# A change to a kernel

A Trainium2 kernel in raw Bass. Each change is traced through the code before it is run; then its result is given, and at the end why.

## The inputs

From the reference program:

~~~python
kernel_name = 'mk_seq_postln_d1_jaxref_r8_e2594e'
_drawn_inputs = setup_inputs
def setup_inputs(seed: int=0):
    np.random.seed(seed)
    _w = jnp.asarray
    def _L0_attn_setup():
        import jax, jax.numpy as jnp
        import numpy as np
        D = 128
        H = 16
        DH = D // H
        B, N = (4, 128)
        key = jax.random.key(seed)
        k0, k1, k2 = jax.random.split(key, 3)
        x = jax.random.normal(k0, (B, N, D), jnp.float32)
        Wkqv = jax.random.normal(k1, (H, D, 2 * D + DH), jnp.float32) * 0.02
        bkqv = jnp.zeros((H, 2 * D + DH), jnp.float32)
        Wp = jax.random.normal(k2, (D, D), jnp.float32) * 0.02
        bp = jnp.zeros((D,), jnp.float32)
        return {'x': x, 'Wkqv': Wkqv, 'bkqv': bkqv, 'Wp': Wp, 'bp': bp}
    _L0_attn_in = _L0_attn_setup()
    def _L0_ffn_setup():
        import jax, jax.numpy as jnp
        import numpy as np
        B, S, D, E, H, K = (4, 256, 128, 8, 512, 2)
        EPS = 1e-06
        def _ln(x, scale, bias):
            m = jnp.mean(x, axis=-1, keepdims=True)
            v = jnp.mean(jnp.square(x - m), axis=-1, keepdims=True)
            return (x - m) * jax.lax.rsqrt(v + EPS) * scale + bias
        key = jax.random.key(seed)
        ks = jax.random.split(key, 4)
        s1 = 1.0 / np.sqrt(D)
        s2 = 1.0 / np.sqrt(H)
        return {'x': jax.random.normal(ks[0], (B, S, D), jnp.float32), 'router_ln_scale': jnp.ones((D,), jnp.float32), 'router_ln_bias': jnp.zeros((D,), jnp.float32), 'router_w': jax.random.normal(ks[1], (E, D), jnp.float32) * s1, 'router_b': jnp.zeros((E,), jnp.float32), 'expert_ln_scale': jnp.ones((E, D), jnp.float32), 'expert_ln_bias': jnp.zeros((E, D), jnp.float32), 'w1': jax.random.normal(ks[2], (E, H, D), jnp.float32) * s1, 'b1': jnp.zeros((E, H), jnp.float32), 'w2': jax.random.normal(ks[3], (E, D, H), jnp.float32) * s2, 'b2': jnp.zeros((E, D), jnp.float32)}
    _L0_ffn_in = _L0_ffn_setup()
    _d = {'L0_attn_x': _L0_attn_in['x'], 'L0_attn_Wkqv': _L0_attn_in['Wkqv'], 'L0_attn_bkqv': _L0_attn_in['bkqv'], 'L0_attn_Wp': _L0_attn_in['Wp'], 'L0_attn_bp': _L0_attn_in['bp'], 'L0_ffn_router_ln_scale': _L0_ffn_in['router_ln_scale'], 'L0_ffn_router_ln_bias': _L0_ffn_in['router_ln_bias'], 'L0_ffn_router_w': _L0_ffn_in['router_w'], 'L0_ffn_router_b': _L0_ffn_in['router_b'], 'L0_ffn_expert_ln_scale': _L0_ffn_in['expert_ln_scale'], 'L0_ffn_expert_ln_bias': _L0_ffn_in['expert_ln_bias'], 'L0_ffn_w1': _L0_ffn_in['w1'], 'L0_ffn_b1': _L0_ffn_in['b1'], 'L0_ffn_w2': _L0_ffn_in['w2'], 'L0_ffn_b2': _L0_ffn_in['b2']}
    _x0 = _d['L0_attn_x']
    _d['L0_attn_x'] = jax.random.normal(jax.random.fold_in(jax.random.key(seed), 1), (4, 512, 128), dtype=_x0.dtype)
    del _x0
    return _d
def setup_inputs(seed=0):
    import zlib
    import numpy as np
    out = dict(_drawn_inputs(seed))
    spreads = {'L0_attn_bkqv': (0.0, 0.1),
     'L0_attn_bp': (0.0, 0.1),
     'L0_ffn_router_ln_scale': (1.0, 0.2),
     'L0_ffn_router_ln_bias': (0.0, 0.1),
     'L0_ffn_router_b': (0.0, 0.1),
     'L0_ffn_expert_ln_scale': (1.0, 0.2),
     'L0_ffn_expert_ln_bias': (0.0, 0.1),
     'L0_ffn_b1': (0.0, 0.1),
     'L0_ffn_b2': (0.0, 0.1)}
    factors = {'L0_attn_Wkqv': 2.936}
    for name, (base, spread) in spreads.items():
        noise = np.random.default_rng([zlib.crc32(name.encode()), seed]).standard_normal(out[name].shape)
        drawn = base * np.exp(spread * noise) if base else spread * noise
        out[name] = jnp.asarray(drawn.astype(out[name].dtype))
    for name, factor in factors.items():
        out[name] = (out[name] * factor).astype(out[name].dtype)
    return out
~~~

## The kernel

This version passes the check below. Parts that the changes do not touch are left out, as marked.

~~~python
from contextlib import ExitStack
import numpy as np
import concourse.bass as bass
from concourse import mybir
B, N, D = 4, 512, 128
H, DH = 16, 8
E, HID = 8, 512
P = 128
JT = N // P
NT = B * JT
T = B * N
HC = HID // P
G = H * B
# ... lines 14 to 18 left out
VC = H * DH + H
EPS_LN, EPS_MOE = 1e-5, 1e-6
MASKED = -1e30
# ... lines 22 to 33 stand in the diff
    def at(self, lag):
        return Step(self.rounds, self.r - lag)
# ... lines 36 to 48 left out
    def half(self):
        return self.rounds + self.r // (2 * B)
    @property
    def parity(self):
        return (self.r // B) % 2
FIRST_STEP, LOOP_STEP, LAST_STEP = -2, 6, G + 3
def attention_steps(eng, emit, after=lambda k: None):
# ... lines 56 to 58 left out
    rounds = G // 8 - 1
# ... lines 60 to 62 left out
    for r in range(LOOP_STEP, LAST_STEP - 8 * rounds + 1):
        emit(Step(rounds, r))
        after(8 * rounds + r)
def wait(eng, sem, value):
# ... lines 67 to 73 stand in the diff
    gates_dram = nc.dram_tensor("gates_by_expert", [E, T], f32, kind="Internal").ap()
    ctx = ExitStack()
    early = ExitStack()
    with ctx:
        def sb(name, shape, dt, stack=ctx):
            return stack.enter_context(nc.sbuf_tensor(name, shape, dt))
        def sem(name):
            return ctx.enter_context(nc.semaphore(name))
        ident = sb("ident", [P, P], f32)
        ident16 = sb("ident16", [P, P], bf16)
        future = sb("future", [P, P], bf16)
        ones = sb("ones", [P, P], f32)
# ... lines 86 to 90 left out
        xs = sb("xs", [P, NT, D], f32)
# ... lines 92 to 106 stand in the diff
        w1_lb_sum = sb("w1_lb_sum", [P, HC], f32)
        b1_s = [sb(f"b1_s{p}", [P, HC], f32) for p in range(2)]
        saT = sb("saT", [P, 2, N], f32)
        x_pre = sb("x_pre", [P, B, JT, D], f32)
# ... lines 111 to 126 left out
        m_all = sb("m_all", [P, H, 2, D], f32r, early)
        v_all = sb("v_all", [P, H, NT, VS], bf16, early)
        s_all = sb("s_all", [P, H, 1 + NT], f32, early)
# ... lines 130 to 137 left out
        o_inv = sb("o_inv", [P, 4, JT], f32, early)
# ... lines 139 to 149 stand in the diff
        p32 = sb("p32", [P, NP, SC], f32, early)
        p_hi = sb("p_hi", [P, NP, SC], f16, early)
        p_lo = sb("p_lo", [P, NP, SC], f16, early)
        t_s = [sb("t_hi", [P, 4, N], f32r, early), sb("t_lo", [P, 4, N], f32r, early)]
# ... lines 154 to 162 left out
        bank = [ctx.enter_context(nc.psum_tensor(f"bank{i}", [P, 512], f32)) for i in range(2)]
        ps_rows = ctx.enter_context(nc.psum_tensor("ps_rows", [P, 3, 512], f32))
        ps_sT = ctx.enter_context(nc.psum_tensor("ps_sT", [P, 3, 512], f32))
        ps_t, ps_o = bank
# ... lines 167 to 176 stand in the diff
        s_sdve = sem("setup_bank_read_by_vector")
# ... lines 178 to 182 left out
        s_xbp = sem("x_plus_bp_ready")
        s_vcw = sem("vc_weights_ready")
        s_v32 = sem("v32_ready")
        s_rw = sem("router_weights_ready")
# ... lines 187 to 192 left out
        s_sT, s_exp, s_mask = sem("scoresT_ready"), sem("exp_ready"), sem("mask_ready")
# ... lines 194 to 207 stand in the diff
        s_mv = [sem(f"moments{b}_ready") for b in range(B)]
        s_rstd_z = [sem(f"rstd_of_both_norms{b}_ready") for b in range(B)]
# ... lines 210 to 212 left out
        s_pairs = sem("logits_compared")
# ... lines 214 to 225 stand in the diff
        s_h, s_g, s_hhi, s_hlo = sem("hidden_in_bank"), sem("gelu_ready"), sem("h_hi_ready"), sem("h_lo_ready")
        s_used, s_yg, s_acc = sem("hidden_units_used"), sem("y_gated"), sem("acc_ready")
        s_fT, s_fmv, s_frstd = sem("moe_out_in_bank"), sem("final_moments"), sem("final_rstd")
# ... lines 229 to 240 stand in the diff
        AFTER_POOL = {66: ["R0"], 67: ["R1", "R2"]}
# ... lines 242 to 254 left out
        class Unit:
            def __init__(self, rounds, r):
                self.rounds, self.r = rounds, r
            def ahead(self, n):
                return Unit(self.rounds, self.r + n)
# ... lines 260 to 266 left out
            def expert(self):
                return self.rounds * 2 + self.r // UNITS
            @property
            def parity(self):
                return (self.r // UNITS) % 2
            @property
            def half(self):
                return self.rounds + self.r // (2 * UNITS)
            @property
            def tile(self):
                return (self.r // HC) % B
            @property
            def chunk(self):
                return self.r % HC
# ... lines 281 to 287 stand in the diff
            for r in range(2 * UNITS):
                emit(Unit(0, r))
            rounds = E // 2 - 1
            with eng.Fori(1, rounds) as i:
# ... lines 292 to 299 left out
        def has_next(unit, n=1):
            return not isinstance(unit.rounds, int) or unit.expert + n < E
        def is_first(unit):
            return isinstance(unit.rounds, int) and unit.expert == 0
        def bank_of(name):
            if name[0] == "C":
                return banks[4 + int(name[1])]
            return mid_bank[mid_order.index(name) % 2]
        def tiles_of(bk):
# ... lines 309 to 330 stand in the diff
                h = rounds * 2 + hh
                p = hh % 2
                first = isinstance(rounds, int)
                if first:
                    sp.wait_ge(s_sact, act_done(J_B))
                    sp.wait_ge(s_sdve, dve_done(J_B - 1))
                else:
                    sp.wait_ge(s_t, h * 4 - 4)
# ... lines 339 to 345 left out
            def head_values(rounds, hh):
# ... lines 347 to 352 left out
                sp.dma_start(v_cur[p][:], v_all[:, h, :, :]).then_inc(s_v[p], 16)
# ... lines 354 to 357 left out
            with sp.Fori(1, H // 2) as i:
                for hh in range(2):
                    head(i, hh)
# ... lines 361 to 368 stand in the diff
                t0 = b * N
                sp.wait_ge(s_gTs, b + 1)
                sp.dma_start(gates_dram[:, t0:t0 + N], gatesT[:, t0:t0 + N]).then_inc(s_gdram[b], 16)
                sp.wait_ge(s_gdram[b], 16)
                for e, s_gb_e in enumerate((s_gb0, s_gb1)):
                    sp.dma_start(gate_b[e][:, t0:t0 + N], gates_dram[e, t0:t0 + N].unsqueeze(0).to_broadcast([P, N])).then_inc(s_gb_e[b], 16)
            def next_loads(unit):
                if unit.r % UNITS == 0 and has_next(unit) and not is_first(unit):
                    e = unit.expert + 1
# ... lines 378 to 385 stand in the diff
                sp.wait_ge(s_fin, b + 1)
                sp.dma_start(out[b].rearrange("(j p) d -> p j d", p=P), x_out[:, b % 2, :, :]).then_inc(s_out[b], 16)
            for b in range(B):
                sp.wait_ge(s_out[b], 16)
        @block.gpsimd
        def _(pool):
            done = [0]
            def link(ins):
                done[0] += 1
                ins.then_inc(s_pchain, 1)
                pool.wait_ge(s_pchain, done[0])
# ... lines 397 to 409 left out
            pool.affine_select(out=order[:], in_=order[:], compare_op=ALU.is_ge, fill=0.0, base=-1,
                               pattern=[[1, E], [-1, E]], channel_multiplier=0).then_inc(s_const, 1)
            ident_b = ident[:].unsqueeze(1).to_broadcast([P, JT, P])
            v4 = v32[:].rearrange("p t (h e) -> p h t e", h=H)
            def subtract_v1():
                pool.wait_ge(s_v1, 1)
                for h0 in range(0, H, 4):
                    hs = slice(h0, h0 + 4)
# ... lines 418 to 426 stand in the diff
                if s.real:
                    pool.wait_ge(s_exp, s.g + 1)
                    pool.sem_inc(s_seen, 1)
                    for at in (0, 7 * P):
# ... lines 431 to 450 left out
            def heads_output(k):
                s = k.at(4)
                if s.real:
# ... lines 454 to 459 left out
                    dst = sa_all[:, s.b * JT:(s.b + 1) * JT, :].rearrange("p j (h e) -> p j h e", h=H)[:, :, s.head, :]
# ... lines 461 to 476 left out
            def choose_experts(b):
                pool.wait_ge(s_pairs, b + 1)
                wait(pool, s_gate, b - 1)
                lg, half = logits[:, b % 2], half_kept[:, b % 2]
# ... lines 481 to 498 left out
            def gate_first_expert(b):
# ... lines 500 to 502 left out
                pool.tensor_tensor(tokens, tokens, gate_b[0][:, b * N:(b + 1) * N], ALU.mult).then_inc(s_acc, 1)
# ... lines 504 to 506 left out
            def full_step(k):
# ... lines 508 to 519 stand in the diff
            attention_steps(pool, full_step, after)
            def unit_step(unit):
# ... lines 522 to 524 left out
                if unit.r % UNITS == 2 and has_next(unit):
                    nxt = unit.ahead(UNITS)
                    bias_product(nxt.expert, nxt.half, nxt.parity)
                if unit.chunk == HC - 1 and not is_first(unit):
# ... lines 529 to 531 left out
                    wait(pool, s_acc, n)
                    pool.tensor_tensor(acc[:, tokens], acc[:, tokens], y_g[:, unit.tile % 2, :], ALU.add).then_inc(s_acc, 1)
            expert_units(pool, unit_step)
            for name in END_POOL:
                do(name)
# ... lines 537 to 563 stand in the diff
            def step(k):
                s = k.at(1)
                if s.real:
                    act.wait_ge(s_sT, s.g + 1)
                    wait(act, s_lo, s.g - NP + 1)
# ... lines 569 to 576 left out
                if s.real:
                    if s.b == 0:
                        act.wait_ge(s_s[s.parity], 16 * s.half + 16)
                    act.wait_ge(s_t, s.g + 1)
                    wait(act, s_sT, s.g - 3)
                    act.activation(t_s[0][:, s.r % 4, :], ps_t[:], ACT.Identity, bias=s_cur[s.parity][:, 0:1]).then_inc(s_thi, 1)
                s = k.at(1)
                if s.real:
# ... lines 585 to 593 stand in the diff
                act.activation(saT[:, b % 2, :], bank_of(f"A{b}"), ACT.Copy).then_inc(s_saT, 1)
            def z_hi(b):
                act.wait_ge(s_zT, b + 1)
                act.activation(xt[0][:, b * N:(b + 1) * N], bank_of(f"G{b}"), ACT.Copy).then_inc(s_zhi, 1)
# ... lines 598 to 600 left out
            def copy_gatesT(b):
                act.wait_ge(s_gT, b + 1)
                act.activation(gatesT[:, b * N:(b + 1) * N], bank_of(f"M{b}")[0:E, :], ACT.Copy).then_inc(s_gTs, 1)
            mid = {"A": copy_saT, "G": z_hi, "L": tanh_of_margins, "M": copy_gatesT}
# ... lines 605 to 612 stand in the diff
                if k == 0:
# ... lines 614 to 618 left out
            def unit_step(unit):
                work_between(unit, UNIT_ACT, {}, do)
                v = unit.ahead(W2_LAG)
                if v.real:
                    act.wait_ge(s_h, v.u + 1)
                    if v.r % UNITS == 0:
                        act.wait_ge(s_b1, v.expert + 1)
                    wait(act, s_used, v.u - NH + 1)
                    act.activation(h32[:, v.r % NH, :], hid_bank_of(v), ACT.Gelu,
                                   bias=b1_s[v.parity][:, v.chunk:v.chunk + 1]).then_inc(s_g, 1)
                    act.wait_ge(s_g, v.u + 1)
# ... lines 630 to 636 stand in the diff
            done = [0]
            def link(ins):
                done[0] += 1
                ins.then_inc(s_vchain, 1)
                dve.wait_ge(s_vchain, done[0])
# ... lines 642 to 688 stand in the diff
                    dve.wait_ge(s_rowsc, s.g + 1)
                    wait(dve, s_diag, s.g - 3)
                    for j in range(JT):
                        bk, at = R_AT[j]
# ... lines 693 to 761 left out
            mid = {"C": residual, "Z": experts_norm, "G": z_lo, "J": compare_logits, "L": gates_of_kept,
# ... lines 763 to 780 stand in the diff
                dve.wait_ge(s_lbs, e + 1)
                b1c = cols[:, C_B1:C_B1 + E * HC].rearrange("p (e c) -> p e c", e=E)[:, e, :]
                dve.tensor_tensor(b1_s[p][:], w1_lb_sum[:], b1c, ALU.add).then_inc(s_b1, 1)
# ... lines 784 to 798 stand in the diff
            def unit_step(unit):
                work_between(unit, UNIT_DVE, LAST_DVE, do)
                v = unit.ahead(W2_LAG)
                if v.real:
                    dve.wait_ge(s_hhi, v.u + 1)
                    dve.tensor_tensor(h_lo[:, v.r % NH, :], h32[:, v.r % NH, :], h_hi[:, v.r % NH, :].bitcast(f32),
                                      ALU.subtract).then_inc(s_hlo, 1)
                if unit.r < 0:
                    return
                if has_next(unit):
# ... lines 809 to 815 stand in the diff
                    dve.wait_ge(s_used, (n + 1) * HC)
                    if is_first(unit):
                        dve.tensor_scalar(acc[:, tokens], y_bank[unit.tile % 2], cols[:, C_B2:C_B2 + 1], None, ALU.add).then_inc(s_yg, 1)
# ... lines 819 to 821 left out
                    elif unit.tile == 0:
                        dve.wait_ge(s_gb[unit.parity], 16 * unit.half)
# ... lines 824 to 832 left out
        def _(pe):
            def three(dst, lhs, rhs, start=True, stop=True):
                pe.matmul(dst, lhs[0], rhs[0], start=start, stop=False)
                pe.matmul(dst, lhs[0], rhs[1], start=False, stop=False)
                return pe.matmul(dst, lhs[1], rhs[0], start=False, stop=stop)
            pe.wait_ge(s_const, 1)
            for n in range(JOBS):
                if n >= 8:
# ... lines 841 to 899 stand in the diff
                    pe.wait_ge(s_thi, s.g + 1)
                    wait(pe, s_max, s.g)
                    for j in range(JT):
                        bk, at = R_AT[j]
                        dst = ps_rows[:, bk, at:at + (j + 1) * P]
# ... lines 905 to 908 left out
                if s.real:
# ... lines 910 to 913 left out
                    for j in range(JT):
                        for m in range(j + 1):
                            at = T_AT[m] + (j - m) * P
# ... lines 917 to 977 left out
            def mid(name):
# ... lines 979 to 989 left out
                else:
                    pe.wait_ge(s_max, G)
                stage[name[0]](int(name[1]), bank_of(name))
# ... lines 993 to 1007 stand in the diff
                        pe.wait_ge(s_w1s, v.expert + 1)
                    if is_first(v) and v.chunk == 0:
                        pe.wait_ge(s_zlo, v.tile + 1)
                    wait(pe, s_g, v.u - PH + 1)
                    c, t0 = v.chunk, v.tile * N
                    three(hid_bank_of(v), [w[:, c * P:(c + 1) * P] for w in w1_s[v.parity]], [w[:, t0:t0 + N] for w in xt]).then_inc(s_h, 1)
                if unit.r < 0:
                    return
                if unit.r % UNITS == 0:
                    pe.wait_ge(s_w2s, unit.expert + 1)
                pe.wait_ge(s_hlo, unit.u + 1)
                n = unit.expert * B + unit.tile
                if unit.chunk == 0:
                    wait(pe, s_yg, n - 1)
# ... lines 1022 to 1036 stand in the diff
    from concourse import mybir as _mybir
# ... lines 1038 to 1045 stand in the diff
    post_ln_layer(nc, *args)
    r = _run(nc, [arrays], core_ids=[0])
    return r.results[0]["out"]
~~~

## The check

Each version is built for the chip and then run in the instruction-level simulator with its race detector on. The run must end, and the outputs must be finite and agree with the reference within bounds. A version can fail by a data race, a semaphore race, a deadlock, NaN or inf, wrong values, a read of memory that it has not written, or a refusal by the build. The simulator fills memory that was never written with NaN and refuses most reads of bytes that still belong to an earlier tile. The race detector takes semaphore waits and drains, with what follows from them, as order. Queue order serves between TensorE's matmuls and transposes, except in the row-tile case below; on another engine it does not order a compute instruction's write after an earlier compute instruction's read, whatever the distance. It also counts as data races, when nothing orders them, two engines on one PSUM bank and 32-partition quadrant, reads included; two matmuls from different row tiles of one tiling mode into one bank and quadrant; and two Pool instructions in which different Q7 cores both read or both write the same 16 partitions, the cores being counted from each operand's start partition. A wait on an engine's compute instruction covers its earlier compute instructions. Most reads of SBUF or PSUM bytes last written under another tensor's name are refused, padding included.

## Change 1, to the kernel above

~~~diff
--- before.py
+++ after.py
@@ -22,12 +22,14 @@
 P_SCALE = float(np.log(64.0))
 T_AT = {0: 0, 1: 4 * P, 3: 7 * P, 2: 8 * P}
 R_AT = {3: (0, 0), 2: (1, 0), 0: (1, 3 * P), 1: (2, 0)}
-C_BK, C_BQ, C_LS, C_LB, C_B2 = 0, H, 2 * H, 2 * H + E, 2 * H + 2 * E
+C_BK, C_BQ, C_LS, C_B2 = 0, H, 2 * H, 2 * H + E
 C_B1 = C_B2 + E
-C_RLS = C_B1 + E * HC
-C_RLB = C_RLS + 1
-C_RW = C_RLB + 1
+C_RLB = C_B1 + E * HC
+C_RLS = C_RLB + 1
+C_RW = C_RLS + 1
 C_ALL = C_RW + E
+R_BV, R_BP, R_RB = 0, H * DH, H * DH + D
+R_ALL = R_RB + E
 class Step:
     def __init__(self, rounds, r):
         self.rounds, self.r = rounds, r
@@ -67,7 +69,7 @@
     if isinstance(value, int) and value <= 0:
         return
     eng.wait_ge(sem, value)
-def post_ln_layer(nc, x, wkqv, bkqv, wp, bp, rls, rlb, rw, rb, els, elb, w1, b1, w2, b2, out):
+def post_ln_layer(nc, x, xT_in, wkT_in, wqT_in, wv_in, wp_in, columns, rows, elb, w1, w1T_in, w2T_in, out):
     f32, f32r = mybir.dt.float32, mybir.dt.float32r
     bf16, f16 = mybir.dt.bfloat16, mybir.dt.float16
     ACT, ALU, AX = mybir.ActivationFunctionType, mybir.AluOpType, mybir.AxisListType
@@ -92,15 +94,16 @@
         xt = [sb("xt_hi", [P, T], f32r), sb("xt_lo", [P, T], f32r)]
         cols = sb("cols", [P, C_ALL], f32)
         rw_s = sb("rw_s", [P, E], f32)
-        rwf = sb("rwf", [P, E], f32)
         rbias = sb("rbias", [P, E], f32)
         rlb_b = sb("rlb_b", [P, P], f32)
-        vc_bias = sb("vc_bias", [P, VC + D], f32)
+        row_bias = sb("row_bias", [P, R_ALL], f32)
+        c_bias = sb("c_bias", [P, H], f32)
         wp_s = sb("wp_s", [D, D], f32)
         lb_b = sb("lb_b", [P, E, D], f32)
         sa_all = sb("sa_all", [P, NT, D], f32)
-        w1_raw = [sb(f"w1_raw{p}", [P, HC, D], f32) for p in range(2)]
-        w2_raw = [sb(f"w2_raw{p}", [D, HID], f32) for p in range(2)]
+        w1_rows = [sb(f"w1_rows{p}", [P, HC, D], f32) for p in range(2)]
+        w1_raw = [sb(f"w1_raw{p}", [D, HID], f32) for p in range(2)]
+        w2_raw = [sb(f"w2_raw{p}", [P, HC, D], f32) for p in range(2)]
         w1_s = [[sb(f"w1_{n}{p}", [D, HID], f32r) for n in ("hi", "lo")] for p in range(2)]
         w2_s = [[sb(f"w2_{n}{p}", [P, HC, D], f32r) for n in ("hi", "lo")] for p in range(2)]
         w1_lb = sb("w1_lb", [P, HC, D], f32)
@@ -139,11 +142,9 @@
         o_sum = sb("o_sum", [P, 2, JT, DH], f32, early)
         setup = ExitStack()
         v32 = sb("v32", [P, NT, H * DH], f32, setup)
-        w_raw = sb("w_raw", [D, H, 2 * D + DH], f32, setup)
         wkT = sb("wkT", [D, H, D + 1], f32, setup)
         wqT = sb("wqT", [D, H, D], f32, setup)
-        rows = sb("rows", [C_ALL, P], f32, setup)
-        row1 = sb("row1", [1, H * DH + D + E], f32, setup)
+        x_T = sb("x_T", [P, T], f32, setup)
         bias_prod = sb("bias_prod", [P, H], f32, setup)
         vc32 = sb("vc32", [P, VC], f32, setup)
         setup.close()
@@ -167,10 +168,14 @@
         banks = [ps_t[:, :], ps_o[:, :]] + [ps_rows[:, i, :] for i in range(3)] + [ps_sT[:, i, :] for i in range(3)]
         sT = ps_sT[:].rearrange("p a n -> p (a n)")[:, 0:SC]
         s_const = sem("const_ready")
-        s_rows_in = sem("small_rows_loaded")
-        s_x_in = [sem(f"x{b}_loaded") for b in range(B)]
+        s_cols_in = sem("columns_loaded")
+        s_rows_in = sem("rows_loaded")
+        s_x_in = sem("x_loaded")
+        s_xT_in = [sem(f"xT{b}_loaded") for b in range(B)]
+        s_xhi, s_xlo = sem("xT_hi_ready"), sem("xT_lo_ready")
         s_w_in = [sem(f"w{i}_loaded") for i in range(4)]
-        s_misc_in = sem("row_biases_loaded")
+        s_wv_in = sem("wv_loaded")
+        s_lb_in = sem("expert_biases_loaded")
         s_wp_in = sem("wp_loaded")
         s_fill = sem("setup_bank_filled")
         s_sact = sem("setup_bank_read_by_scalar")
@@ -194,14 +199,13 @@
         s_seen = sem("exp_seen_by_pool")
         s_hi, s_lo, s_pv, s_o = sem("p_hi_ready"), sem("p_lo_ready"), sem("pv_ready"), sem("o_saved")
         block = ctx.enter_context(nc.Block())
-        J_X, J_W, J_R, J_M, J_B, J_V = 0, 4, 12, 13, 21, 22
+        J_B, J_V = H // 2, H // 2 + 1
         JOBS = J_V + NT // 2
-        act_reads = [n < J_V and not (J_W <= n < J_R and (n - J_W) % 2) for n in range(JOBS)]
-        dve_reads = [not (J_W <= n < J_R and (n - J_W) % 2 == 0) for n in range(JOBS)]
+        X_SPLIT = (5, 6, 7, 8)
         def act_done(n):
-            return sum(act_reads[:n + 1])
+            return min(n + 1, J_V)
         def dve_done(n):
-            return sum(dve_reads[:n + 1])
+            return n + 1
         s_inv, s_osum, s_sa = sem("o_inverse_ready"), sem("o_sum_steps"), sem("sa_ready")
         s_saT_ps, s_saT = sem("saT_in_bank"), sem("saT_ready")
         s_att, s_xpre = sem("attention_out_in_bank"), sem("x_pre_ready")
@@ -214,12 +218,12 @@
         s_margin, s_tanh = sem("margins_ready"), sem("tanh_ready")
         s_gate, s_gT, s_gTs = sem("gates_ready"), sem("gatesT_in_bank"), sem("gatesT_ready")
         s_gdram = [sem(f"gates{b}_in_dram") for b in range(B)]
+        s_w1r_in = [sem(f"w1_rows_loaded{p}") for p in range(2)]
         s_w1_in = [sem(f"w1_loaded{p}") for p in range(2)]
         s_w2_in = [sem(f"w2_loaded{p}") for p in range(2)]
         s_gb0 = [sem(f"first_gates_broadcast{b}") for b in range(B)]
         s_gb1 = [sem(f"second_gates_broadcast{b}") for b in range(B)]
         s_gb = [sem(f"gates_broadcast{p}") for p in range(2)]
-        s_wT = sem("expert_weightsT_in_banks")
         s_w1s, s_w2hi, s_w2s = sem("w1_split"), sem("w2_hi_ready"), sem("w2_split")
         s_w1h = sem("w1_hi_ready")
         s_lb, s_lbs, s_b1 = sem("w1_lb_ready"), sem("w1_lb_summed"), sem("b1_ready")
@@ -229,12 +233,10 @@
         s_fin = sem("final_ready")
         s_out = [sem(f"out{b}_stored") for b in range(B)]
         UNITS = B * HC
-        PH = 2
-        hid_bank = banks[0:2]
+        PH = 4
+        hid_bank = banks[0:2] + banks[4:6]
         mid_bank = banks[2:4]
-        w_bank = banks[4:6]
         y_bank = banks[6:8]
-        setup_w_bank = banks[6:8]
         AFTER_PE = {64: ["A0"], 65: ["C0", "A1"], 66: ["C1", "A2", "C2"], 67: ["A3", "C3"]}
         AFTER_ACT = {64: ["A0"], 65: ["A1"], 66: ["A2"], 67: ["A3"]}
         AFTER_DVE = {66: ["C0"], 67: ["C1", "Z0", "C2"]}
@@ -281,7 +283,7 @@
         def hid_bank_of(unit):
             return hid_bank[unit.r % PH]
         W2_LAG = 3
-        PREP_PE, PREP_W1HI, PREP_W1LO, PREP_W2HI, PREP_W2LO, PREP_B1 = 3, 4, 5, 5, 6, 7
+        PREP_W1HI, PREP_W1LO, PREP_W2HI, PREP_W2LO, PREP_B1 = 4, 5, 5, 6, 8
         def expert_units(eng, emit):
             for r in range(-W2_LAG, 0):
                 emit(Unit(0, r))
@@ -309,22 +311,22 @@
             return bk.rearrange("p (j n) -> p j n", j=JT)
         @block.sync
         def _(sp):
-            for b in range(B):
-                sp.dma_start(xs[:, b * JT:(b + 1) * JT, :], x[b].rearrange("(j p) d -> p j d", p=P)).then_inc(s_x_in[b], 16)
-            for dst, src in ((rows[C_BK:C_BK + H], bkqv[:, 0:D]), (rows[C_BQ:C_BQ + H], bkqv[:, D:2 * D]),
-                             (rows[C_LS:C_LS + E], els), (rows[C_LB:C_LB + E], elb), (rows[C_B2:C_B2 + E], b2),
-                             (rows[C_B1:C_B1 + E * HC], b1.rearrange("e (c h) -> (e c) h", c=HC)),
-                             (rows[C_RLS:C_RLS + 1], rls.unsqueeze(0)), (rows[C_RLB:C_RLB + 1], rlb.unsqueeze(0)),
-                             (rows[C_RW:C_RW + E], rw)):
-                sp.dma_start(dst, src).then_inc(s_rows_in, 16)
-            sp.dma_start(row1[:, 0:H * DH].rearrange("p (h e) -> p h e", h=H), bkqv[:, 2 * D:].unsqueeze(0)).then_inc(s_misc_in, 16)
-            sp.dma_start(row1[:, H * DH:H * DH + D], bp.unsqueeze(0)).then_inc(s_misc_in, 16)
-            sp.dma_start(row1[:, H * DH + D:], rb.unsqueeze(0)).then_inc(s_misc_in, 16)
-            sp.dma_start(wp_s[:], wp).then_inc(s_wp_in, 16)
-            sp.dma_start(lb_b[:], elb.unsqueeze(0).to_broadcast([P, E, D])).then_inc(s_misc_in, 16)
+            sp.dma_start(cols[:], columns).then_inc(s_cols_in, 16)
+            for i in range(4):
+                sp.dma_start(wkT[:, 4 * i:4 * i + 4, :], wkT_in[:, 4 * i:4 * i + 4, :]).then_inc(s_w_in[i], 16)
+            sp.dma_start(vc32[:, 0:H * DH], wv_in).then_inc(s_wv_in, 16)
+            sp.dma_start(row_bias[:], rows.unsqueeze(0).to_broadcast([P, R_ALL])).then_inc(s_rows_in, 16)
+            sp.dma_start(xs[:], x.rearrange("b (j p) d -> p (b j) d", p=P)).then_inc(s_x_in, 16)
+            sp.dma_start(wp_s[:], wp_in).then_inc(s_wp_in, 16)
+            sp.dma_start(lb_b[:], elb.unsqueeze(0).to_broadcast([P, E, D])).then_inc(s_lb_in, 16)
             def load_weights(e, p):
-                sp.dma_start(w1_raw[p][:], w1[e].rearrange("(c h) d -> h c d", c=HC)).then_inc(s_w1_in[p], 16)
-                sp.dma_start(w2_raw[p][:], w2[e]).then_inc(s_w2_in[p], 16)
+                sp.dma_start(w1_raw[p][:], w1T_in[e]).then_inc(s_w1_in[p], 16)
+                sp.dma_start(w2_raw[p][:], w2T_in[e].rearrange("(c h) d -> h c d", c=HC)).then_inc(s_w2_in[p], 16)
+                sp.dma_start(w1_rows[p][:], w1[e].rearrange("(c h) d -> h c d", c=HC)).then_inc(s_w1r_in[p], 16)
+            def raw_weights_used(n):
+                sp.wait_ge(s_w1s, n)
+                sp.wait_ge(s_w2s, n)
+                sp.wait_ge(s_lb, n)
             load_weights(0, 0)
             load_weights(1, 1)
             def head(rounds, hh):
@@ -361,8 +363,7 @@
                     head_values(i, hh)
             def load_gates(e, p):
                 sp.dma_start(gate_b[p][:], gates_dram[e, :].unsqueeze(0).to_broadcast([P, T])).then_inc(s_gb[p], 16)
-            sp.wait_ge(s_wT, 1)
-            sp.wait_ge(s_lb, 1)
+            raw_weights_used(1)
             load_weights(2, 0)
             sp.wait_ge(s_o, G)
             for b in range(B):
@@ -378,8 +379,7 @@
                     wait(sp, s_acc, (e - 1) * B)
                     load_gates(e, 1 - unit.parity)
                 if unit.r % UNITS == 2 * HC and has_next(unit, 2) and not is_first(unit):
-                    sp.wait_ge(s_wT, unit.expert + 1)
-                    sp.wait_ge(s_lb, unit.expert + 1)
+                    raw_weights_used(unit.expert + 1)
                     load_weights(unit.expert + 2, unit.parity)
             expert_units(sp, lambda unit: next_loads(unit) if unit.r >= 0 else None)
             for b in range(B):
@@ -418,9 +418,9 @@
                     ins = pool.tensor_tensor(v4[:, hs], v4[:, hs], v_all[:, hs, :, 0:DH], ALU.subtract)
                 ins.then_inc(s_v_rest, 1)
             def bias_product(e, half, p):
-                pool.wait_ge(s_w1_in[p], 16 * half + 16)
+                pool.wait_ge(s_w1r_in[p], 16 * half + 16)
                 wait(pool, s_lbs, e)
-                pool.tensor_tensor(w1_lb[:], w1_raw[p][:], lb_b[:, e, :].unsqueeze(1).to_broadcast([P, HC, D]),
+                pool.tensor_tensor(w1_lb[:], w1_rows[p][:], lb_b[:, e, :].unsqueeze(1).to_broadcast([P, HC, D]),
                                    ALU.mult).then_inc(s_lb, 1)
             def step(k):
                 s = k.at(1)
@@ -508,12 +508,13 @@
                 step(k)
                 heads_output(k)
             def after(k):
-                if k == -1:
-                    pool.wait_ge(s_misc_in, 16 * 4)
+                if k == 2:
+                    pool.wait_ge(s_lb_in, 16)
                     bias_product(0, 0, 0)
                 if k == 3:
-                    pool.wait_ge(s_sdve, dve_done(JOBS - 1))
-                    pool.tensor_tensor(xs[:], xs[:], vc_bias[:, VC:VC + D].unsqueeze(1).to_broadcast([P, NT, D]), ALU.add).then_inc(s_xbp, 1)
+                    pool.wait_ge(s_x_in, 16)
+                    pool.wait_ge(s_rows_in, 16)
+                    pool.tensor_tensor(xs[:], xs[:], row_bias[:, R_BP:R_BP + D].unsqueeze(1).to_broadcast([P, NT, D]), ALU.add).then_inc(s_xbp, 1)
                 for name in AFTER_POOL.get(k, []):
                     do(name)
             subtract_v1()
@@ -537,27 +538,20 @@
         @block.scalar
         def _(act):
             for i in range(4):
-                act.dma_start(w_raw[:, 4 * i:4 * i + 4, :], wkqv[4 * i:4 * i + 4].rearrange("h d e -> d h e")).then_inc(s_w_in[i], 16)
-            act.wait_ge(s_const, 1)
-            for n in range(JOBS):
-                if not act_reads[n]:
-                    continue
+                act.dma_start(wqT[:, 4 * i:4 * i + 4, :], wqT_in[:, 4 * i:4 * i + 4, :]).then_inc(s_w_in[i], 16)
+            for b in range(B):
+                act.dma_start(x_T[:, b * N:(b + 1) * N], xT_in[:, b * N:(b + 1) * N]).then_inc(s_xT_in[b], 16)
+            for n in range(J_V):
                 act.wait_ge(s_fill, n + 1)
                 bk = banks[n % 8]
-                if n == J_R:
-                    ins = act.activation(cols[:], bk[:, 0:C_ALL], ACT.Copy)
-                elif n < J_W:
-                    b = n - J_X
-                    ins = act.activation(xt[0][:, b * N:(b + 1) * N], bk, ACT.Copy)
-                elif n < J_R:
-                    h0 = 4 * ((n - J_W) // 2)
-                    ins = act.activation(wkT[:, h0:h0 + 4, 0:D], bk.rearrange("p (a n) -> p a n", a=4), ACT.Copy)
-                elif n < J_B:
-                    i = n - J_M
-                    ins = act.activation(m_all[:, 2 * i:2 * i + 2, 0, :], bk.rearrange("p (a n) -> p a n", a=2)[:, :, 0:D], ACT.Copy)
+                if n < J_B:
+                    act.activation(m_all[:, 2 * n:2 * n + 2, 0, :], bk.rearrange("p (a n) -> p a n", a=2)[:, :, 0:D], ACT.Copy).then_inc(s_sact, 1)
                 else:
-                    ins = act.activation(s_all[:, :, 0], bk[:, 0:H], ACT.Copy)
-                ins.then_inc(s_sact, 1)
+                    act.activation(s_all[:, :, 0], bk[:, 0:H], ACT.Copy).then_inc(s_sact, 1)
+                if n in X_SPLIT:
+                    b = X_SPLIT.index(n)
+                    act.wait_ge(s_xT_in[b], 16)
+                    act.activation(xt[0][:, b * N:(b + 1) * N], x_T[:, b * N:(b + 1) * N], ACT.Copy).then_inc(s_xhi, 1)
             v4 = v32[:].rearrange("p t (h e) -> p h t e", h=H)
             act.wait_ge(s_v32, NT // 2)
             act.activation(v_all[:, :, :, 0:DH], v4, ACT.Copy).then_inc(s_v1, 1)
@@ -585,9 +579,9 @@
                     act.wait_ge(s_mask, s.g + 1)
                     wait(act, s_pv, s.g - NP + 1)
                     act.activation(p_hi[:, s.r % NP, :], p32[:, s.r % NP, :], ACT.Copy).then_inc(s_hi, 1)
-            def w2_hi(e, p, banks_w=w_bank):
-                act.wait_ge(s_wT, e + 1)
-                act.activation(w2_s[p][0][:], banks_w[1].rearrange("p (c n) -> p c n", c=HC), ACT.Copy).then_inc(s_w2hi, 1)
+            def w2_hi(e, half, p):
+                act.wait_ge(s_w2_in[p], 16 * half + 16)
+                act.activation(w2_s[p][0][:], w2_raw[p][:], ACT.Copy).then_inc(s_w2hi, 1)
             def copy_saT(b):
                 act.wait_ge(s_saT_ps, b + 1)
                 wait(act, s_att, b - 1)
@@ -605,8 +599,8 @@
             def do(name):
                 mid[name[0]](int(name[1]))
             def after(k):
-                if k == -2:
-                    w2_hi(0, 0, setup_w_bank)
+                if k == 3:
+                    w2_hi(0, 0, 0)
                 if k == -1:
                     act.wait_ge(s_v_rest, 1)
                     act.activation(v_all[:, :, :, DH:2 * DH], v4, ACT.Copy).then_inc(s_v1, 1)
@@ -630,7 +624,7 @@
                     act.activation(h_hi[:, v.r % NH, :], h32[:, v.r % NH, :], ACT.Copy).then_inc(s_hhi, 1)
                 if unit.r >= 0 and unit.r % UNITS == PREP_W2HI and has_next(unit):
                     nxt = unit.ahead(UNITS)
-                    w2_hi(nxt.expert, nxt.parity)
+                    w2_hi(nxt.expert, nxt.half, nxt.parity)
             expert_units(act, unit_step)
         @block.vector
         def _(dve):
@@ -642,47 +636,38 @@
             dve.wait_ge(s_const, 1)
             link(dve.tensor_copy(onesr[:], ones[:]))
             dve.memset(v_all[:, :, :, 3 * DH:VS], 1.0)
+            dve.wait_ge(s_cols_in, 16)
+            dve.tensor_tensor(bias_prod[:], cols[:, C_BK:C_BK + H], cols[:, C_BQ:C_BQ + H], ALU.mult)
+            dve.tensor_scalar(rw_s[:], cols[:, C_RW:C_RW + E], cols[:, C_RLS:C_RLS + 1], None, ALU.mult)
+            dve.tensor_copy(rlb_b[:], cols[:, C_RLB:C_RLB + 1].to_broadcast([P, P])).then_inc(s_rw, 1)
             for n in range(JOBS):
-                if not dve_reads[n]:
-                    continue
                 dve.wait_ge(s_fill, n + 1)
                 bk = banks[n % 8]
-                if n == J_R:
+                v = bk.rearrange("p (a n) -> p a n", a=2)
+                if n < J_B:
                     dve.wait_ge(s_sact, act_done(n))
-                    dve.tensor_copy(wkT[:, :, D], cols[:, C_BK:C_BK + H]).then_inc(s_sdve, 1)
-                    link(dve.tensor_tensor(bias_prod[:], cols[:, C_BK:C_BK + H], cols[:, C_BQ:C_BQ + H], ALU.mult))
-                    link(dve.tensor_scalar(rw_s[:], cols[:, C_RW:C_RW + E], cols[:, C_RLS:C_RLS + 1], None, ALU.mult))
-                    link(dve.tensor_copy(rlb_b[:], cols[:, C_RLB:C_RLB + 1].to_broadcast([P, P])))
-                    dve.tensor_copy(rwf[:], cols[:, C_RW:C_RW + E]).then_inc(s_rw, 1)
-                elif n < J_W:
-                    b = n - J_X
-                    dve.wait_ge(s_sact, act_done(n))
-                    dve.tensor_tensor(xt[1][:, b * N:(b + 1) * N], bk, xt[0][:, b * N:(b + 1) * N].bitcast(f32),
-                                      ALU.subtract).then_inc(s_sdve, 1)
-                elif n < J_R:
-                    h0 = 4 * ((n - J_W) // 2)
-                    dve.tensor_copy(wqT[:, h0:h0 + 4, :], bk.rearrange("p (a n) -> p a n", a=4)).then_inc(s_sdve, 1)
-                elif n < J_B:
-                    i = n - J_M
-                    v = bk.rearrange("p (a n) -> p a n", a=2)
-                    dve.wait_ge(s_sact, act_done(n))
-                    dve.tensor_copy(vc32[:, H * DH + 2 * i:H * DH + 2 * i + 2], v[:, :, D])
-                    dve.tensor_tensor(m_all[:, 2 * i:2 * i + 2, 1, :], v[:, :, 0:D],
-                                      m_all[:, 2 * i:2 * i + 2, 0, :].bitcast(f32), ALU.subtract).then_inc(s_sdve, 1)
+                    ins = dve.tensor_copy(vc32[:, H * DH + 2 * n:H * DH + 2 * n + 2], v[:, :, D])
+                    if n == J_B - 1:
+                        ins.then_inc(s_vcw, 1)
+                    dve.tensor_tensor(m_all[:, 2 * n:2 * n + 2, 1, :], v[:, :, 0:D],
+                                      m_all[:, 2 * n:2 * n + 2, 0, :].bitcast(f32), ALU.subtract).then_inc(s_sdve, 1)
                 elif n == J_B:
                     dve.wait_ge(s_sact, act_done(n))
-                    dve.tensor_copy(rbias[:], bk[:, H + VC + D:H + VC + D + E])
-                    dve.tensor_copy(vc_bias[:], bk[:, H:H + VC + D]).then_inc(s_sdve, 1)
-                    for i in range(4):
-                        dve.wait_ge(s_w_in[i], 16)
-                    dve.tensor_copy(vc32[:, 0:H * DH].rearrange("p (h e) -> p h e", h=H), w_raw[:, :, 2 * D:]).then_inc(s_vcw, 1)
+                    dve.wait_ge(s_rows_in, 16)
+                    dve.tensor_tensor(rbias[:], bk[:, 2 * H:2 * H + E], row_bias[:, R_RB:R_RB + E], ALU.add)
+                    dve.tensor_copy(c_bias[:], bk[:, H:2 * H]).then_inc(s_sdve, 1)
+                    dve.wait_ge(s_sdve, dve_done(n))
                 else:
                     i = n - J_V
-                    v = bk.rearrange("p (a n) -> p a n", a=2)
                     dve.tensor_tensor(v32[:, 2 * i:2 * i + 2, :], v[:, :, 0:H * DH],
-                                      vc_bias[:, 0:H * DH].unsqueeze(1).to_broadcast([P, 2, H * DH]), ALU.add).then_inc(s_v32, 1)
+                                      row_bias[:, R_BV:R_BV + H * DH].unsqueeze(1).to_broadcast([P, 2, H * DH]), ALU.add).then_inc(s_v32, 1)
                     dve.tensor_tensor(s_all[:, :, 1 + 2 * i:3 + 2 * i].rearrange("p h a -> p a h"), v[:, :, H * DH:VC],
-                                      vc_bias[:, H * DH:VC].unsqueeze(1).to_broadcast([P, 2, H]), ALU.add).then_inc(s_sdve, 1)
+                                      c_bias[:].unsqueeze(1).to_broadcast([P, 2, H]), ALU.add).then_inc(s_sdve, 1)
+                if n in X_SPLIT:
+                    b = X_SPLIT.index(n)
+                    dve.wait_ge(s_xhi, b + 1)
+                    dve.tensor_tensor(xt[1][:, b * N:(b + 1) * N], x_T[:, b * N:(b + 1) * N], xt[0][:, b * N:(b + 1) * N].bitcast(f32),
+                                      ALU.subtract).then_inc(s_xlo, 1)
             def step(k):
                 s = k.at(-1)
                 if s.real:
@@ -763,18 +748,17 @@
                    "U": last_residual, "V": last_norm}
             def do(name):
                 mid[name[0]](int(name[1]))
-            def w1_hi(e, p, banks_w=w_bank):
-                dve.wait_ge(s_wT, e + 1)
-                dve.tensor_scalar(w1_s[p][0][:], banks_w[0], scale_of(e), None, ALU.mult).then_inc(s_w1h, 1)
-            def w1_lo(e, p, banks_w=w_bank):
+            def w1_hi(e, half, p):
+                dve.wait_ge(s_w1_in[p], 16 * half + 16)
+                dve.tensor_scalar(w1_s[p][0][:], w1_raw[p][:], scale_of(e), None, ALU.mult).then_inc(s_w1h, 1)
+            def w1_lo(e, half, p):
                 dve.wait_ge(s_w1h, e + 1)
-                dve.scalar_tensor_tensor(w1_s[p][1][:], banks_w[0], scale_of(e), w1_s[p][0][:].bitcast(f32),
+                dve.scalar_tensor_tensor(w1_s[p][1][:], w1_raw[p][:], scale_of(e), w1_s[p][0][:].bitcast(f32),
                                          op0=ALU.mult, op1=ALU.subtract).then_inc(s_w1s, 1)
-            def w2_lo(e, p, banks_w=w_bank):
+            def w2_lo(e, half, p):
                 dve.wait_ge(s_w2hi, e + 1)
-                dve.tensor_tensor(w2_s[p][1][:], banks_w[1].rearrange("p (c n) -> p c n", c=HC), w2_s[p][0][:].bitcast(f32),
-                                  ALU.subtract).then_inc(s_w2s, 1)
-            def hidden_bias(e, p):
+                dve.tensor_tensor(w2_s[p][1][:], w2_raw[p][:], w2_s[p][0][:].bitcast(f32), ALU.subtract).then_inc(s_w2s, 1)
+            def hidden_bias(e, half, p):
                 dve.wait_ge(s_lb, e + 1)
                 wait(dve, s_b1, e)
                 dve.tensor_reduce(w1_lb_sum[:], w1_lb[:], AX.X, ALU.add).then_inc(s_lbs, 1)
@@ -784,15 +768,13 @@
             def scale_of(e):
                 return cols[:, C_LS + e:C_LS + e + 1] if isinstance(e, int) else cols[:, C_LS:C_LS + E][:, bass.ds(e, 1)]
             def after(k):
-                if k == -2:
-                    w1_hi(0, 0, setup_w_bank)
-                    w1_lo(0, 0, setup_w_bank)
-                    w2_lo(0, 0, setup_w_bank)
+                for at, job in ((2, w1_hi), (3, w1_lo), (4, w2_lo), (5, hidden_bias)):
+                    if k == at:
+                        job(0, 0, 0)
                 if k == 0:
                     dve.wait_ge(s_v1, 2)
                     v4 = v32[:].rearrange("p t (h e) -> p h t e", h=H)
                     dve.tensor_tensor(v_all[:, :, :, 2 * DH:3 * DH], v4, v_all[:, :, :, DH:2 * DH], ALU.subtract).then_inc(s_v_all, 1)
-                    hidden_bias(0, 0)
                 for name in AFTER_DVE.get(k, []):
                     do(name)
             attention_steps(dve, step, after)
@@ -809,7 +791,7 @@
                     nxt = unit.ahead(UNITS)
                     for at, job in ((PREP_W1HI, w1_hi), (PREP_W1LO, w1_lo), (PREP_W2LO, w2_lo), (PREP_B1, hidden_bias)):
                         if unit.r % UNITS == at:
-                            job(nxt.expert, nxt.parity)
+                            job(nxt.expert, nxt.half, nxt.parity)
                 if unit.chunk == HC - 1:
                     n = unit.expert * B + unit.tile
                     tokens = slice(unit.tile * N, (unit.tile + 1) * N)
@@ -841,59 +823,29 @@
                     pe.wait_ge(s_sact, act_done(n - 8))
                     pe.wait_ge(s_sdve, dve_done(n - 8))
                 bk = banks[n % 8]
-                if n == J_R:
-                    pe.wait_ge(s_rows_in, 16 * 9)
-                    ins = pe.transpose(bk[:, 0:C_ALL], rows[:], ident[0:C_ALL, 0:C_ALL])
-                elif n < J_W:
-                    b = n - J_X
-                    pe.wait_ge(s_x_in[b], 16)
-                    for j in range(JT):
-                        ins = pe.transpose(bk[:, j * P:(j + 1) * P], xs[:, b * JT + j, :], ident[:])
-                elif n < J_R:
-                    i = n - J_W
-                    pe.wait_ge(s_w_in[i // 2], 16)
-                    for a in range(4):
-                        ins = pe.transpose(bk[:, a * D:(a + 1) * D], w_raw[:, 4 * (i // 2) + a, (i % 2) * D:(i % 2 + 1) * D], ident[:])
-                elif n < J_B:
-                    i = n - J_M
-                    pe.wait_ge(s_sact, act_done(J_W + 2 * (i // 2)))
-                    pe.wait_ge(s_sdve, dve_done(J_R))
+                if n < J_B:
+                    if n % 2 == 0:
+                        pe.wait_ge(s_w_in[n // 2], 32)
                     for a in range(2):
-                        ins = pe.matmul(bk[:, a * 256:a * 256 + D + 1], wqT[:, 2 * i + a, :], wkT[:, 2 * i + a, :], start=True, stop=True)
+                        ins = pe.matmul(bk[:, a * 256:a * 256 + D + 1], wqT[:, 2 * n + a, :], wkT[:, 2 * n + a, :], start=True, stop=True)
                 elif n == J_B:
+                    pe.wait_ge(s_rw, 1)
                     for h in range(H):
                         pe.matmul(bk[:, h:h + 1], wkT[:, h, 0:D], cols[:, C_BQ + h:C_BQ + h + 1], start=True, stop=True)
-                    pe.wait_ge(s_misc_in, 16 * 4)
-                    pe.wait_ge(s_rw, 1)
-                    pe.matmul(bk[:, H:H + H * DH], ones[0:1, :], row1[:, 0:H * DH], start=True, stop=True)
-                    pe.matmul(bk[:, H + H * DH:H + VC], ones[:], bias_prod[:], start=True, stop=True)
-                    pe.matmul(bk[:, H + VC:H + VC + D], ones[0:1, :], row1[:, H * DH:H * DH + D], start=True, stop=True)
-                    rbk = bk[:, H + VC + D:H + VC + D + E]
-                    pe.matmul(rbk, ones[0:1, :], row1[:, H * DH + D:], start=True, stop=False)
-                    ins = pe.matmul(rbk, rlb_b[:], rwf[:], start=False, stop=True)
+                    pe.matmul(bk[:, H:2 * H], ones[:], bias_prod[:], start=True, stop=True)
+                    ins = pe.matmul(bk[:, 2 * H:2 * H + E], rlb_b[:], cols[:, C_RW:C_RW + E], start=True, stop=True)
                 else:
                     i = n - J_V
                     if i == 0:
+                        pe.wait_ge(s_wv_in, 16)
                         pe.wait_ge(s_vcw, 1)
+                    pe.wait_ge(s_xlo, 2 * i // JT + 1)
                     for a in range(2):
                         t = 2 * i + a
                         for part in range(2):
                             ins = pe.matmul(bk[:, a * 256:a * 256 + VC], xt[part][:, t * P:(t + 1) * P].bitcast(f32), vc32[:],
                                             start=(part == 0), stop=(part == 1))
                 ins.then_inc(s_fill, 1)
-            def transpose_weights(e, half, p, banks_w=w_bank):
-                pe.wait_ge(s_w1_in[p], 16 * half + 16)
-                pe.wait_ge(s_w2_in[p], 16 * half + 16)
-                wait(pe, s_w1s, e)
-                wait(pe, s_w2s, e)
-                for c in range(HC):
-                    pe.transpose(banks_w[0][:, c * P:(c + 1) * P], w1_raw[p][:, c, :], ident[:])
-                for c in range(HC):
-                    ins = pe.transpose(banks_w[1][:, c * P:(c + 1) * P], w2_raw[p][:, c * P:(c + 1) * P], ident[:])
-                ins.then_inc(s_wT, 1)
-            pe.wait_ge(s_sdve, dve_done(JOBS - 7))
-            transpose_weights(0, 0, 0, setup_w_bank)
-            pe.wait_ge(s_sdve, dve_done(JOBS - 5))
             def step(k):
                 s = k.at(-1)
                 if s.real:
@@ -993,15 +945,16 @@
             def after(k):
                 if k == -2:
                     pe.wait_ge(s_sdve, dve_done(JOBS - 1))
-                if k == -1:
-                    pe.wait_ge(s_w1s, 1)
-                    pe.wait_ge(s_w2s, 1)
                 for name in AFTER_PE.get(k, []):
                     mid(name)
+            pe.wait_ge(s_sact, act_done(J_B))
+            pe.wait_ge(s_sdve, dve_done(J_V))
             attention_steps(pe, step, after)
             pe.wait_ge(s_o, G)
             def unit_step(unit):
                 work_between(unit, UNIT_PE, LAST_PE, mid)
+                if isinstance(unit.rounds, int) and unit.u == -1:
+                    pe.wait_ge(s_xpre, B)
                 v = unit.ahead(W2_LAG)
                 if v.real:
                     if v.r % UNITS == 0:
@@ -1022,15 +975,29 @@
                 ins = three(y_bank[unit.tile % 2], [w[:, unit.chunk, :] for w in w2_s[unit.parity]],
                             [w[:, unit.r % NH, :] for w in (h_hi, h_lo)], start=(unit.chunk == 0), stop=(unit.chunk == HC - 1))
                 ins.then_inc(s_used, 1)
-                if unit.r % UNITS == PREP_PE and has_next(unit):
-                    nxt = unit.ahead(UNITS)
-                    transpose_weights(nxt.expert, nxt.half, nxt.parity)
             expert_units(pe, unit_step)
             for name in END_PE:
                 mid(name)
-_INS = ["L0_attn_x", "L0_attn_Wkqv", "L0_attn_bkqv", "L0_attn_Wp", "L0_attn_bp", "L0_ffn_router_ln_scale",
-        "L0_ffn_router_ln_bias", "L0_ffn_router_w", "L0_ffn_router_b", "L0_ffn_expert_ln_scale",
-        "L0_ffn_expert_ln_bias", "L0_ffn_w1", "L0_ffn_b1", "L0_ffn_w2", "L0_ffn_b2"]
+def lay_out(i):
+    wkqv, bkqv = i["L0_attn_Wkqv"], i["L0_attn_bkqv"]
+    wk, wq, wv = wkqv[:, :, 0:D], wkqv[:, :, D:2 * D], wkqv[:, :, 2 * D:]
+    bk, bq, bv = bkqv[:, 0:D], bkqv[:, D:2 * D], bkqv[:, 2 * D:]
+    columns = [bk.T, bq.T, i["L0_ffn_expert_ln_scale"].T, i["L0_ffn_b2"].T, i["L0_ffn_b1"].reshape(E * HC, P).T,
+               i["L0_ffn_router_ln_bias"][:, None], i["L0_ffn_router_ln_scale"][:, None], i["L0_ffn_router_w"].T]
+    return {
+        "x": i["L0_attn_x"],
+        "xT": i["L0_attn_x"].reshape(T, D).T,
+        "wkT": np.concatenate([wk.transpose(2, 0, 1), bk.T[:, :, None]], axis=2),
+        "wqT": wq.transpose(2, 0, 1),
+        "wv": wv.transpose(1, 0, 2).reshape(D, H * DH),
+        "wp": i["L0_attn_Wp"],
+        "columns": np.concatenate(columns, axis=1),
+        "rows": np.concatenate([bv.reshape(-1), i["L0_attn_bp"], i["L0_ffn_router_b"]]),
+        "expert_ln_bias": i["L0_ffn_expert_ln_bias"],
+        "w1": i["L0_ffn_w1"],
+        "w1T": i["L0_ffn_w1"].transpose(0, 2, 1),
+        "w2T": i["L0_ffn_w2"].transpose(0, 2, 1),
+    }
 def kernel(**inputs):
     import numpy as _np
     import concourse.bacc as _bacc
@@ -1038,8 +1005,8 @@
     from concourse.bass_utils import run_bass_kernel_spmd as _run
     nc = _bacc.Bacc("TRN2", target_bir_lowering=False, num_devices=1)
     arrays, args = {}, []
-    for name in _INS:
-        a = _np.ascontiguousarray(inputs[name])
+    for name, a in lay_out({n: _np.asarray(v) for n, v in inputs.items()}).items():
+        a = _np.ascontiguousarray(a)
         arrays[f"in_{name}"] = a
         args.append(nc.dram_tensor(f"in_{name}", a.shape, _mybir.dt.from_np(a.dtype), kind="ExternalInput").ap())
     args.append(nc.dram_tensor("out", (B, N, D), _mybir.dt.float32, kind="ExternalOutput").ap())
~~~

### Trace

1. Hunks in order.
   - Constants: C_LB goes, C_RLB and C_RLS swap, R_* is added.
   - Signature: host-transposed inputs.
   - SBUF: rwf and vc_bias go; row_bias, c_bias and w1_rows come; w1_raw and w2_raw change shape. In setup, w_raw, rows and row1 go and x_T comes.
   - Semaphores: s_cols_in, s_xT_in, s_xhi, s_xlo, s_wv_in, s_lb_in and s_w1r_in come; s_misc_in and s_wT go.
   - Jobs: J_B=8, J_V=9, JOBS=17. PH=4 with hidden banks 0, 1, 4, 5.
   - Sync: new loads and `raw_weights_used`. Pool: bias_product at k=2, new waits at k=3.
   - Scalar and Vector: shorter job loops, x split at n=5..8, weights split straight from SBUF.
   - PE: transposes removed, waits before `attention_steps` replaced, `s_xpre` wait at unit -1.
   - Host: `lay_out`.

2. Layouts. H=16, E=8, HC=4 give C_LS=32, C_B2=40, C_B1=48, C_RLB=80, C_RLS=81, C_RW=82, C_ALL=90. The `columns` list has widths 16,16,8,8,32,1,1,8 = 90, with bias before scale, so it matches. `rows` is 128+128+8 = R_ALL = 264. wkT is [k,h,d] with bk as column 128, as the earlier transpose plus copy gave. w1T is [E,D,HID]; w2T rearranged is [h,c,d]; both equal the old transposed banks. In `x.rearrange("b (j p) d -> p (b j) d")`, the b stride 65536 equals 4 times the j stride 16384, so the group merges.

3. Setup loads. `s_w_in[i]` receives 16 from the wkT load and 16 from the wqT load; PE waits 32 for n=0,2,4,6, the full total, before heads 2n..2n+3. The Trainium skill's DMA page says only the full count means landed, and 32 is reached only by both. cols goes through `s_cols_in` to Vector, and PE waits `s_rw`, which also covers bias_prod and rlb_b. vc32 has two writers, covered by `s_wv_in` and `s_vcw`; the latter is on the n=7 copy and covers the earlier ones.

4. x split. Scalar at n=5..8 waits `s_xT_in[b]`, writes xt[0] and raises s_xhi to 1..4. Vector waits b+1, writes xt[1] and raises s_xlo. PE value job i waits 2i//4+1: i=0 gives 1, i=3 gives 2, i=7 gives 4; its tokens lie in that batch. No cycle arises, since n=8 precedes job 9 on both engines. c_bias is read by Vector itself, after `dve.wait_ge(s_sdve, dve_done(n))` = 9.

5. Does t_s or p32 overwrite x_T, wkT or v32 too soon? The setup area shrinks to 33472 bytes (8192+8256+8192+8192+64+576) and v32 remains first in it. Scalar's t_hi write waits s_t. PE's s_t covers its own wkT reads and, through s_xlo, both engines' x_T reads. That closes x_T and wkT. Persistent growth is about 4 KB for w1_rows; the total cannot be formed.

6. Expert buffers once the PE transposes are gone. Does w1_hi for expert e+1 overwrite w1_s while PE still reads expert e-1? At r=4 Vector first waits s_hhi for unit r=7. That follows Scalar's gelu, which waits s_h for r=7 of expert e. PE issues that hidden matmul after every matmul of e-1, and the skill's TensorE page states that matmuls complete in order. Scalar's w2_hi at r=5 sits behind s_h for r=8. Both close. Reloads wait on s_w1s, s_w2s and s_lb, which cover all readers of w1_raw, w2_raw and w1_rows.

7. First expert. Vector jobs run at k=2,3,4,5, pool at k=2 and scalar at k=3. The unrolled opening runs k=-2..5, so each is called once, and each wait looks back to an equal or earlier k. hidden_bias at r=8 still precedes unit 13, where Scalar first needs the next b1.

8. Hidden banks. v=2 uses bank 4, which C0 used, and is issued at unit -1 behind `pe.wait_ge(s_xpre, B)`. v=3 uses bank 5. Reuse waits s_g at v.u-3. Where Vector does C3 is left out; an item placed at or before unit -1 does not block, as its waits need only v=0 and v=1.

9. Setup banks. Jobs use `banks[n % 8]`: n=0..7 on banks 0..7, n=8 on bank 0, n=9..15 on banks 1..7, and n=16 on bank 0. Inside the loop, job 16 waits act_done(8)=9 and dve_done(8)=9, freeing bank 0 from J_B. Vector reads bank 0 for job 16 twice, into v32 and into s_all, and only then raises s_sdve from 16 to 17.

10. What does PE write next? Ahead of attention stand `pe.wait_ge(s_sact, act_done(J_B))` = 9 and `pe.wait_ge(s_sdve, dve_done(J_V))` = 10. The latter covers bank 1 (n=9) only. The wait for 17 stands in `after(-2)`, after step(-2). Is bank 0 written in step(-2)? PE's step opens with `s = k.at(-1)` and immediately `pe.wait_ge(s_thi, s.g + 1)`. At k=-1 that is g=0, so s_thi must reach 1, and Scalar raises it only after `act.wait_ge(s_t, s.g + 1)`, reading `ps_t`. The matmul that raises s_t to 1 must therefore be issued by PE before k=-1, hence within step(-2). `ps_t` is bank 0.

11. Could another wait order it? The old code had 30 jobs, n=22..29 on banks 6,7,0,1,2,3,4,5, and waited dve_done(JOBS-5), n=25: exactly banks 0 and 1 free before step(-2). That fits the deduction. In the new order the last job has wrapped onto bank 0. The first m_all load waits only s_sact 9 and s_sdve 8, as printed, so it brings no order after job 16. The s_all load may wait longer, but Scalar's side consumes it via s_s. The lines of the t stage itself and of the load's issue are left out; nothing printed supplies s_sdve 17.

12. Consequence. PE's first t matmul writes bank 0, all quadrants, with Vector's two job-16 reads of the same bank unordered. Same-engine matmul order does not involve Vector. The skill's PSUM page calls a TensorE write beside a VectorE read of one bank and quadrant a collision. Even if the DMA latency keeps them apart in time, no semaphore does.

13. Weighing. Layouts, counts and the expert pipeline hold. The early wait stops at job 9 although job 16 is the last user of bank 0. A data race on bank 0 at the start of attention is the expected first failure; the residual doubt is an unseen wait in the t stage.

Verdict before the run: it fails with a data race (chance of passing: 14 in 100).

### Result

The version failed with a data race.

~~~text
PsumBankConflict: PSUM bank conflict (core 0): DVE READ(bank0) and the earlier PE WRITE(bank0) both use PSUM bank 0, partitions 0-31, and nothing orders them: the earlier instruction is PE instruction #68 and engine DVE is only synchronized with PE instructions through #66.
Prior Instruction I-3079 :  PE Matmult out=[dt.float32@bank0_set:[[512, 128], [1, 512]]] in=[dt.float32r@xt_lo_set:[[2048, 128], [1, 512]], dt.float32r@m_cur0_set:[[256, 128], [1, 128]]] start_tensor_calc=False stop_tensor_calc=False tile_size=(128, 128) tile_position=(0, 0) 
Current Instruction I-2030 : DVE TensorTensor wait:S[setup_bank_filled]>=17 out=[dt.float32@v32_set+1792:[[2048, 128], [1, 256]]] in=[dt.float32@bank0_set:[[512, 128], [256, 2], [1, 128]], dt.float32@row_bias_set:[[264, 128], [0, 2], [1, 128]]] op=AluOpType.add  update:S[v32_ready]++1
~~~

## Trying a fix

Steps 9 to 12 found this fault. Vector's `v32` add reads bank0 after `setup_bank_filled` 17, while PE instruction #68 already writes it; Vector is synchronized only through #66. The repair must supply `s_sdve` 17 before `attention_steps`, where 10 is awaited.

~~~diff
--- before.py
+++ after.py
@@ -949,5 +949,5 @@
                     mid(name)
             pe.wait_ge(s_sact, act_done(J_B))
-            pe.wait_ge(s_sdve, dve_done(J_V))
+            pe.wait_ge(s_sdve, dve_done(JOBS - 1))
             attention_steps(pe, step, after)
             pe.wait_ge(s_o, G)
~~~

The wait becomes 17, reached only after both of Vector's reads for job 16, so banks 0 and 1 are free before the first attention matmul. Vector's setup loop needs no attention result from PE, so no cycle should arise. The remaining risk is a hidden second fault: the reuse of the setup area, the `s_xpre` wait at unit -1, or the four hidden banks. The printed waits appear to close these, so passing is likely. Chance of passing: 85 in 100.

The patched version passed the check.

The run confirms that an awaited `s_sdve` of 17 ahead of `attention_steps` closes the race, and no hidden fault showed; the patched version was not run on a chip. The patch cures the fault without surplus order, since job 16 is both the last job and the last user of bank 0. It gives up the overlap of step(-2) with Vector's last setup jobs. The same wait in `after(-2)` is now redundant.

## Why change 1 failed

The rule that decides is in the check and in the Trainium skill's PSUM page: two engines on one bank and quadrant need order between them. That page says an overlap on a chip raises `PSUM_COLLISION` and mostly gives the reader wrong data. Before the change, job 24 was the last on bank 0, and `dve_done(JOBS - 5)`, which covers job 25, was awaited ahead of attention.

The trace in hindsight. Steps 9 to 12 decided it, and they hold. The message settles step 11's open doubt: no unseen wait in the t stage or in the `m_cur0` load orders the write after job 16. Step 8 rested on left-out lines for the place of C3, and step 7 on the left-out opening loop of `attention_steps`. The failing run tests neither; the patched version keeps both arrangements and passes.

To carry over. When a change alters the length or order of a sequence that rotates over PSUM banks, recompute which job last uses each bank, and compare that job's number with the wait standing before the next phase's first write to the bank, not one placed after its first step.
